# A change to a kernel

A Trainium2 kernel in raw Bass. Each change is traced through the code before it is run; then its result is given, and at the end why.

## The inputs

From the reference program:

~~~python
kernel_name = 'mk_cond_resid_d2_seqx_r8_08b205'
~~~

The reference program's inputs, by name, type and shape:

~~~text
x: float32 [128, 32, 256]
cond_2048: float32 [128, 256]
L0_cond_W_emb: float32 [256, 512]
L0_cond_b_emb: float32 [512]
L0_cond_g_norm: float32 [256]
L0_cond_W_qkv: float32 [256, 768]
L0_cond_g_q: float32 [16]
L0_cond_g_k: float32 [16]
L0_cond_W_out: float32 [256, 256]
L1_cond_W_ih: float32 [256, 768]
L1_cond_W_hh: float32 [256, 768]
L1_cond_b_ih: float32 [768]
L1_cond_b_hh: float32 [768]
~~~

## The kernel

This version passes the check below. Parts that the changes do not touch are left out, as marked.

~~~python
from contextlib import ExitStack
import concourse.bass as bass
from concourse import mybir
F32 = mybir.dt.float32
F32R = mybir.dt.float32r
ALU = mybir.AluOpType
ACT = mybir.ActivationFunctionType
AX_X = mybir.AxisListType.X
P = 128
B, T, D = 128, 32, 256
HEADS, DH = 16, 16
KC = D // P
GB = P // T
NG = B // GB
HC = HEADS // KC
PB = 32
NB = P // PB
KEY_STRIPS = ((0, 1), (1, 2), (3, 1))
BANK = 512
VW = DH + 1
RMS_EPS = 1e-6
SUM_SCALE_X = (4.0 / D) ** 0.5
SUM_SCALE_QK = (4.0 / DH) ** 0.5
LAG_QK = 3
PE_X2T, PE_V, PE_S, PE_PV, PE_QKT, PE_OUT, PE_XT, PE_QK = 11, 4, 7, 8, 5, 10, 2, 3
ACT_LN, ACT_V, ACT_X2T, ACT_QKT, ACT_EXP, ACT_SQX, ACT_SQK, ACT_OT, ACT_XN, ACT_XHAT = 1, 4, 11, 5, 7, 0, 3, 9, 2, 1
DVE_QKN, DVE_SS, DVE_OT, DVE_MAX, DVE_RCP, DVE_XMOD, DVE_RES, DVE_O, DVE_PT = 4, 3, 8, 6, 7, 1, 9, 7, 6
POOL_XN, POOL_KEYS, POOL_OT, POOL_XLO, POOL_NEWTON = 3, 6, 10, 3, 1
SP_V, SP_KEYS = 5, 6
UNROLL = 4
FIRST_INPUTS = 13
FIRST_NORMED = 4
# ... lines 33 to 38 stand in the diff
    nc: bass.Bass, x, cond, w_emb, b_emb, g_norm, w_qkv, g_q, g_k, w_out, w_ih, w_hh, b_ih, b_hh, out,
):
    ctx = ExitStack()
    with ctx:
        def sb(name, shape, dt=F32):
            return ctx.enter_context(nc.sbuf_tensor(name, shape, dt))
        def bank(name):
            return ctx.enter_context(nc.psum_tensor(name, [P, BANK], F32))
        def sem(name):
            return ctx.enter_context(nc.semaphore(name))
        ident = sb("ident", [P, P])
        stage_w = sb("stage_w", [P, KC, 3 * D])
        stage_wo = sb("stage_wo", [P, KC, D])
        w_emb_sb = sb("w_emb_sb", [P, KC, 2 * D])
        w_hh_sb = sb("w_hh_sb", [P, KC, 3 * D])
        wqkv_hi = sb("wqkv_hi", [P, KC, 3 * D], F32R)
        wqkv_lo = sb("wqkv_lo", [P, KC, 3 * D], F32R)
        wo_parts = sb("wo_parts", [P, 2, KC, D], F32R)
        wo_hi, wo_lo = wo_parts[:, 0, :, :], wo_parts[:, 1, :, :]
        pair_hi = wo_parts
        wih_hi = sb("wih_hi", [P, KC, 3 * D], F32R)
        wih_lo = sb("wih_lo", [P, KC, 3 * D], F32R)
        vec_rows = sb("vec_rows", [8, P])
        vec_cols = sb("vec_cols", [P, 8])
        bemb = vec_cols[:, 0:4]
        gnorm = vec_cols[:, 4:6]
        gq_col, gk_col = vec_cols[:, 6:7], vec_cols[:, 7:8]
        bemb1 = sb("bemb1", [P, KC])
        gqk = sb("gqk", [P, 1])
        head_rows = sb("head_rows", [P, P // DH])
        parity = sb("parity", [P, 2])
        gqk_parity = sb("gqk_parity", [P, 2])
        mod_scale = sb("mod_scale", [P, KC, NG, GB])
        mod_shift = sb("mod_shift", [P, KC, NG, GB])
        condT = sb("condT", [P, KC, B])
        h = sb("h", [P, 4, D])
        hT_hi = sb("hT_hi", [P, KC, B], F32R)
        hT_lo = sb("hT_lo", [P, KC, B], F32R)
        x2_rows = w_emb_sb[:, :, :].rearrange("p c (s d) -> p (c s) d", s=2)
        cond_sb = h[:, 3, :]
        x_in = sb("x_in", [P, NG, D + 1])
# ... lines 80 to 198 left out
        v_ready = sem("v_ready")
# ... lines 200 to 221 left out
        x2T_ps = sem("x2T_ps")
        x2T_ready = sem("x2T_ready")
# ... lines 224 to 246 left out
        def group(base, u, lag, count=NG):
            g = base + (u - lag)
            if isinstance(g, int) and not 0 <= g < count:
                return None
            return g
        def later(g, n):
            return not isinstance(g, int) or g >= n
# ... lines 254 to 265 left out
        def turn_is(base, u, number):
            return isinstance(base, int) and base + u == number
        def capped(g, n):
            return min(g + n, NG) if isinstance(g, int) else g + n
        def norm_item(base, u, lag):
            n = group(base, u, lag, NG + LAG_QK)
            return None if isinstance(n, int) and n < LAG_QK else n
        def norm_columns(n):
            return 0, (NS - 1 if isinstance(n, int) and not FIRST_NORMED <= n < NG else NS)
# ... lines 275 to 278 left out
        def pair_index(base, n):
            return (base // 4) * 2 + n if isinstance(base, int) else turn[0] * 2 + n
        def has_pair(base, n):
            return not isinstance(base, int) or base // 2 + n < T // 2
# ... lines 283 to 298 left out
        def _(sp):
# ... lines 300 to 322 left out
            def place_values(v, slot):
                sp.wait_ge(v_ready, v + 1)
                for b in range(2 if isinstance(v, int) and v in SHARED_VALUES else GB):
# ... lines 326 to 329 left out
            def place_keys(g, slot):
                sp.wait_ge(k_masked_ready, g + 1)
                strips = KEY_STRIPS[:-1] if isinstance(g, int) and g == NG - 1 else KEY_STRIPS
# ... lines 333 to 337 left out
            def body(base, u):
                if turn_is(base, u, SP_V):
                    place_values(0, 0)
                    place_values(1, 1)
                g = group(base, u, SP_KEYS)
                if g is not None:
                    place_keys(g, (u - SP_KEYS) % 2)
                if turn_is(base, u, SP_KEYS):
                    place_values(2, 2)
                v = group(base, u, SP_V)
                if v is not None and not (isinstance(v, int) and (v <= 2 or v >= NG - 3)):
                    place_values(v, (u - SP_V) % 4)
                v = group(base, u, SP_V + 1)
                if isinstance(v, int) and v >= NG - 3:
                    place_values(v, (u - SP_V - 1) % 4)
                if turn_is(base, u, SP_KEYS + 1):
# ... lines 354 to 382 left out
        def _(pool):
# ... lines 384 to 388 left out
            def mask_keys(k, slot):
# ... lines 390 to 392 left out
                if isinstance(k, int) and k == 0:
# ... lines 394 to 398 left out
            def shift(g, slot):
                pool.wait_ge(xmod_ready, g + 1)
                if isinstance(g, int) and g == 0:
# ... lines 402 to 425 left out
                    pool.wait_ge(w_ps, o - 1)
                pool.tensor_tensor(oT_lo[:, slot, :].rearrange("p (c b t) -> p b c t", c=KC, b=GB),
                                   oT[:, slot, :].rearrange("p (b c t) -> p b c t", c=KC, b=GB),
                                   oT_hi[:, slot, :].bitcast(F32).rearrange("p (c b t) -> p b c t", c=KC, b=GB),
                                   ALU.subtract).then_inc(oT_lo_ready, 1)
            def input_low_part(g, slot):
                pool.wait_ge(xn_hi_ready, g + 1)
                if later(g, 2):
                    pool.wait_ge(v_ps, g - 1)
                pool.tensor_tensor(xn_lo[:, slot, :], xn[:, slot, :], xn_hi[:, slot, :].bitcast(F32),
                                   ALU.subtract).then_inc(xn_lo_ready, 1)
            def newton(n, nslot):
                lo, hi = norm_columns(n)
                y0, a, b = rs0[:, nslot, lo:hi], newton_a[:, nslot, lo:hi], newton_b[:, nslot, lo:hi]
                pool.wait_ge(rs0_ready, n + 1)
                pool.tensor_tensor(a, y0, y0, ALU.mult).then_inc(newton_step, 1)
                pool.wait_ge(newton_step, (n - LAG_QK) * 3 + 1)
                pool.tensor_tensor(b, a, ss[:, nslot, lo:hi], ALU.mult).then_inc(newton_step, 1)
                pool.wait_ge(newton_step, (n - LAG_QK) * 3 + 2)
                pool.tensor_tensor(a, threes[:, lo:hi], b, ALU.subtract).then_inc(newton_step, 1)
                pool.wait_ge(newton_step, (n - LAG_QK) * 3 + 3)
                pool.tensor_tensor(rs[:, nslot, lo:hi], a, y0, ALU.mult).then_inc(rs_ready, 1)
            def body(base, u):
                g = group(base, u, POOL_XN)
                if g is not None:
                    shift(g, (u - POOL_XN) % 2)
                k = group(base, u, POOL_KEYS)
                if k is not None:
                    mask_keys(k, (u - POOL_KEYS) % 2)
                if turn_is(base, u, POOL_XLO + 1):
                    first_state()
                o = group(base, u, POOL_OT)
                if o is not None and not turn_is(base, u, NG - 1 + POOL_OT):
                    attention_low_part(o, (u - POOL_OT) % 2)
                g = group(base, u, POOL_XLO)
                if g is not None:
                    input_low_part(g, (u - POOL_XLO) % 2)
                n = norm_item(base, u, POOL_NEWTON)
                if n is not None:
                    newton(n, (u - POOL_NEWTON) % 2)
# ... lines 466 to 472 stand in the diff
            def state_weights(k, half):
                cols = slice(half * 3 * P, half * 3 * P + 3 * P)
                pool.wait_ge(whh_hi_ready, k + 1)
                pool.tensor_tensor(wqkv_lo[:, k, cols], w_hh_sb[:, k, cols], wqkv_hi[:, k, cols].bitcast(F32),
                                   ALU.subtract).then_inc(whh_lo_ready, 1)
            pool.memset(threes[:, :], 3.0).then_inc(threes_ready, 1)
            pool.memset(square_qk[:, :, DH:DH + 1], 4.0 * RMS_EPS).then_inc(eps_ready, 1)
            pool.memset(v_rows[:, :, :, DH:VW], 1.0).then_inc(ones_ready, 1)
            pool.memset(v_diag[:, :, :, :, :], 0.0).then_inc(ones_ready, 1)
            pool.wait_ge(threes_ready, 1)
            pool.wait_ge(ones_ready, 2)
            pool.wait_ge(qk_loaded[1], 16)
            pool.tensor_copy(wqkv_hi[:, 1, 0:2 * D], stage_w[:, 1, 0:2 * D]).then_inc(wqk_hi_ready[1], 1)
            pool.wait_ge(wqk_hi_ready[1], 1)
            pool.wait_ge(first_norm, 6)
            pool.tensor_tensor(wqkv_lo[:, 1, 0:2 * D], stage_w[:, 1, 0:2 * D], wqkv_hi[:, 1, 0:2 * D].bitcast(F32),
                               ALU.subtract).then_inc(wqk_ready, 1)
            pipeline(pool, body, NG - 1 + POOL_OT)
            pool.wait_ge(x2T_ready, NG)
            def high_pair(u, slot):
                pool.tensor_copy(pair_hi[:, slot, :, :], x2T_pair(u)).then_inc(pair_hi_ready, 1)
            def low_pair(u, slot):
                pool.wait_ge(pair_hi_ready, u + 1)
                pool.sem_inc(pair_high_seen, 1)
                pool.tensor_tensor(pair_lo[:, slot, :, :], x2T_pair(u), pair_hi[:, slot, :, :].bitcast(F32),
                                   ALU.subtract).then_inc(pair_lo_ready, 1)
            pool.wait_ge(pair_lo_ready, 1)
            high_pair(1, 1)
            low_pair(1, 1)
            def step(base, s):
                t = base + s
                for c in range(KC):
                    pool.wait_ge(z_ready[c], t + 1)
                    pool.tensor_tensor(zh[:, c, :], z_g[:, c, :], h[:, (s + 3) % 4, c * P:c * P + P],
                                       ALU.mult).then_inc(zh_ready[c], 1)
                if isinstance(t, int) and t == T - 1:
                    return
                pool.wait_ge(h_ready[0], t + 1)
                pool.wait_ge(h_ready[1], t + 1)
                pool.wait_ge(x2_loaded[s], 4 * base + 16)
# ... lines 513 to 521 left out
        def _(act):
# ... lines 523 to 558 left out
            def second_norms():
                second = slice(FIRST_PAIR, FIRST_NORMED)
                act.wait_ge(ssx_ready, FIRST_NORMED)
                act.activation(norm_first[:, 2, second], norm_first[:, 0, second], ACT.Ln).then_inc(ln_ready, LAG_QK)
                act.wait_ge(ln_ready, LAG_QK)
                act.activation(norm_first[:, 3, second], norm_first[:, 2, second], ACT.Exp, scale=-0.5)\
                   .then_inc(rs0_ready, LAG_QK)
# ... lines 566 to 574 left out
            def place_values(v, first, last):
                act.wait_ge(v_ready, v + 1)
# ... lines 577 to 608 left out
            def roots(n, nslot):
                lo, hi = norm_columns(n)
                act.wait_ge(ssqk_ready, n - LAG_QK + 1)
# ... lines 612 to 617 left out
            def values(v, slot):
# ... lines 619 to 621 left out
                act.copy(v_rows[:, slot, :, 0:DH], p_v.rearrange("p (h d) -> p h d", h=HEADS)).then_inc(v_ready, 1)
            def result(d):
                act.wait_ge(x2T_ps, d + 1)
                act.copy(x2T[:, :].rearrange("p (c t g b) -> p c t g b", c=KC, t=T, b=GB)[:, :, :, d, :],
                         p_x2T.rearrange("p (c b t) -> p c t b", c=KC, b=GB)).then_inc(x2T_ready, 1)
            def first_pair_columns():
                act.wait_ge(x2T_ready, NG - 1)
# ... lines 629 to 636 left out
            def store_results(o, slot):
                act.wait_ge(x2_ready, o + 1)
                groups = out_groups[:, bass.ds(o - 1, 2), :] if not isinstance(o, int) else out_groups[:, o - 1:o + 1, :]
                act.dma_start(groups, x2[:, slot - 1:slot + 1, :]).then_inc(x2_stored[slot // 2], 16)
            def queries_keys(g, slot):
                act.wait_ge(qkT_ps, g + 1)
                if later(g, 2):
                    act.wait_ge(k_masked_ready, g - 1)
                    act.wait_ge(s_ps, g - 1)
                act.copy(qkT[:, slot, :], p_qkT[:, :]).then_inc(qkT_ready, 1)
# ... lines 647 to 649 left out
            def input_squares(n, nslot):
                if isinstance(n, int):
# ... lines 652 to 654 left out
                        for loaded in x_loaded[FIRST_LOOPED // 4:]:
                            act.wait_ge(loaded, 16)
                act.wait_ge(ssx_ready, n)
                if later(n, LAG_QK + 2):
                    act.wait_ge(rs_ready, n - LAG_QK - 1)
                act.sem_inc(square_x_free, 1)
                act.activation(square_x[:, :], x_in[:, n, :], ACT.Square, scale=SUM_SCALE_X,
                               accum_out=ss[:, nslot, NS - 1:NS]).then_inc(ssx_ready, 1)
            def query_key_squares(g, slot):
                act.wait_ge(qk_ps, g + 1)
                if isinstance(g, int) and g == 0:
                    act.wait_ge(eps_ready, 2)
                act.activation(square_qk[:, :, 0:DH], p_qk[slot][:, :].rearrange("p (h d) -> p h d", d=DH), ACT.Square,
                               scale=SUM_SCALE_QK).then_inc(sq_ready, 1)
            def attention_high_part(g, slot):
                act.wait_ge(oT_ready, g + 1)
                if later(g, 2):
                    act.wait_ge(w_ps, g - 1)
                act.copy(oT_hi[:, slot, :].rearrange("p (c b t) -> p b c t", c=KC, b=GB),
                         oT[:, slot, :].rearrange("p (b c t) -> p b c t", c=KC, b=GB)).then_inc(oT_hi_ready, 1)
            def input_high_part(m, slot):
                act.wait_ge(xn_ready, m + 1)
                if later(m, 2):
                    act.wait_ge(v_ps, m - 1)
                act.copy(xn_hi[:, slot, :], xn[:, slot, :]).then_inc(xn_hi_ready, 1)
            def scaled_input(n, slot):
                first = isinstance(n, int) and n < FIRST_NORMED
                if first and n < FIRST_PAIR:
                    act.wait_ge(first_norm, 6)
                elif first:
                    act.wait_ge(second_norm, 4)
                else:
                    act.wait_ge(rs_ready, n - LAG_QK + 1)
                if later(n, 2):
                    act.wait_ge(xT_ps, n - 1)
                act.sem_inc(xhat_free, 1)
                act.activation(xhat[:, slot, :], x_in[:, n, 0:D], ACT.Copy,
                               scale=norm_first[:, 6, n:n + 1] if first else rs[:, slot, NS - 1:NS])\
                   .then_inc(xhat_ready, 1)
            def body(base, u):
# ... lines 695 to 700 stand in the diff
                if turn_is(base, u, NG - 1 + ACT_X2T):
                    act.wait_ge(gates_clear[1], 1)
                    set_gates(1)
# ... lines 704 to 715 stand in the diff
                    exponentials(g, (u - ACT_EXP) % 2)
                for c in range(KC):
                    if turn_is(base, u, NG + c):
                        gate_weights(c)
                n = group(base, u, ACT_SQX)
                if n is not None and later(n, FIRST_NORMED):
                    input_squares(n, (u - ACT_SQX) % 2)
                g = group(base, u, ACT_SQK)
                if g is not None:
                    query_key_squares(g, (u - ACT_SQK) % 2)
# ... lines 726 to 731 stand in the diff
                if m is not None:
                    input_high_part(m, (u - ACT_XN) % 2)
                n = group(base, u, ACT_XHAT)
                if n is not None and not turn_is(base, u, ACT_XHAT + 1):
                    scaled_input(n, (u - ACT_XHAT) % 2)
                if turn_is(base, u, ACT_XHAT):
                    shifts()
                    scaled_input(1, 1)
                    second_squares()
                for i in range(2 * KC):
                    if turn_is(base, u, GATE_LOADS + i):
                        load_gate_weights(i)
                if turn_is(base, u, ACT_XN):
                    second_norms()
                    value_weights()
                    first_state()
                for v in SHARED_VALUES:
# ... lines 749 to 755 stand in the diff
                for k in range(KC):
                    if turn_is(base, u, NG + ACT_V + k):
                        state_weights(k)
                if turn_is(base, u, NG - 3 + ACT_OT):
                    act.wait_ge(bias_ready, 1)
                    act.wait_ge(gates_clear[0], 1)
                    set_gates(0)
            pipeline(act, body, NG - 1 + ACT_X2T)
            def step(base, s):
                t = base + s
                e = s % 2
                if later(t, 1):
                    for c in range(KC):
                        act.wait_ge(hT_ps[c], t)
                        act.copy(hT_hi[:, c, :], hT_banks[c]).then_inc(hi_ready[c], 1)
                    if not (isinstance(t, int) and t == T - 1):
                        set_gates(1 - e)
                def reset_gate(c):
                    act.wait_ge(rz_ps[c], t + 1)
                    act.activation(r_g[:, c, :], rz_banks[e][:, c, 0:P], ACT.Sigmoid).then_inc(r_ready[c], 1)
                def update_gate(c):
                    act.activation(z_g[:, c, :], rz_banks[e][:, c, P:2 * P], ACT.Sigmoid).then_inc(z_ready[c], 1)
                def new_gate(c):
                    act.wait_ge(npre_ready[c], t + 1)
                    act.activation(n_g[:, c, :], npre[:, c, :], ACT.Tanh).then_inc(n_ready[c], 1)
                reset_gate(0)
                update_gate(0)
                reset_gate(1)
                new_gate(0)
                update_gate(1)
                new_gate(1)
            gru_steps(act, step)
            act.wait_ge(last_y_ready[1], 1)
            act.dma_start(out[:, T - 1, P:D], x2_rows[:, 3, P:D]).then_inc(out_done[3], 16)
        @block.vector
        def _(dve):
            dve.memset(operands[:, 0:KD], 0.0).then_inc(k_diag_clear, 1)
            dve.wait_ge(ident_ready, 1)
            dve.tensor_reduce(head_rows[:, :], ident[:, :].rearrange("p (h d) -> p h d", d=DH),
                              AX_X, ALU.add).then_inc(parity_step, 1)
# ... lines 796 to 825 left out
            def second_norms():
                second = [norm_first[:, i, FIRST_PAIR:FIRST_NORMED] for i in range(7)]
                dve.wait_ge(rs0_ready, LAG_QK)
# ... lines 829 to 856 left out
            def normalized(g, slot, nslot):
                dve.wait_ge(rs_ready, g + 1)
                if later(g, 2):
                    dve.wait_ge(qkT_ps, g - 1)
                dve.tensor_tensor(qkn[:, slot, :].rearrange("p (h d) -> p h d", d=DH),
                                  p_qk[slot][:, :].rearrange("p (h d) -> p h d", d=DH),
                                  rs[:, nslot, 0:2 * HEADS].unsqueeze(2).broadcast_to([P, 2 * HEADS, DH]),
                                  ALU.mult).then_inc(qkn_ready, 1)
# ... lines 865 to 882 left out
                dve.tensor_reduce(row_max[:, slot, :].rearrange("p (i h) -> p i h", i=2), s_heads, AX_X,
                                  ALU.max).then_inc(max_ready, 1)
            def shifted_scores(g, slot):
                dve.wait_ge(max_ready, g + 1)
                if later(g, 2):
                    dve.wait_ge(probsT_ready, g - 1)
                dve.tensor_tensor(logits[:, slot, :].rearrange("p (i h k) -> p i h k", i=2, k=T), s_heads,
                                  row_max[:, slot, :].rearrange("p (i h) -> p i h", i=2).unsqueeze(3)
                                  .broadcast_to([P, 2, HEADS // 2, T]),
                                  ALU.subtract).then_inc(logits_ready, 1)
            o_heads = p_o[:, 0:GB * HEADS // 4 * VW].rearrange("p (n f) -> p n f", f=VW)
            def reciprocals(o, slot):
                dve.wait_ge(o_ps, o + 1)
                dve.reciprocal(inv_sum[:, slot, :], o_heads[:, :, DH]).then_inc(inv_ready, 1)
            def attention_output(o, slot):
                dve.wait_ge(inv_ready, o + 1)
                dve.tensor_tensor(o_sb[:, slot, :].rearrange("p (n d) -> p n d", d=DH), o_heads[:, :, 0:DH],
                                  inv_sum[:, slot, :].unsqueeze(2).broadcast_to([P, HEADS, DH]),
                                  ALU.mult).then_inc(o_ready, 1)
            def modulated(g, slot):
                dve.wait_ge(xT_ps, g + 1)
                if isinstance(g, int) and g == 0:
                    dve.wait_ge(scale_ready, 1)
                if later(g, 2):
                    dve.wait_ge(xn_ready, g - 1)
                dve.tensor_tensor(xmod[:, slot, :].rearrange("p (c b t) -> p c b t", c=KC, b=GB),
                                  p_xT.rearrange("p (c b t) -> p c b t", c=KC, b=GB),
                                  mod_scale[:, :, g, :].unsqueeze(3).broadcast_to([P, KC, GB, T]),
                                  ALU.mult).then_inc(xmod_ready, 1)
            def residual(o, slot):
                dve.wait_ge(w_ps, o + 1)
                if later(o, 4):
                    dve.wait_ge(x2T_ps, o - 3)
                    dve.wait_ge(x2_stored[slot // 2], (o - slot) * 4)
                dve.tensor_tensor(x2[:, slot, :], p_w, x_in[:, o, 0:D], ALU.add).then_inc(x2_ready, 1)
            def probs_transposed(g, slot):
                dve.wait_ge(probs_ready, g + 1)
                if later(g, 2):
                    dve.wait_ge(o_ps, g - 1)
                dve.transpose(probsT[:, slot, :, :].rearrange("p h q -> p (h q)"), logits[:, slot, :])\
# ... lines 923 to 929 stand in the diff
                    sums_of_squares(g, u % 2)
                o = group(base, u, DVE_OT)
                if o is not None:
                    attention_transposed(o, (u - DVE_OT) % 2)
                g = group(base, u, DVE_MAX)
# ... lines 935 to 959 stand in the diff
                if turn_is(base, u, DVE_XMOD):
                    weights_and_gains()
                if turn_is(base, u, DVE_XMOD + 1):
                    second_norms()
                    value_weights()
                if turn_is(base, u, 5):
                    output_weights()
            pipeline(dve, body, NG - 1 + DVE_RES)
            def first_pair_low(columns, done):
                dve.tensor_tensor(pair_columns(pair_lo[:, 0, :, :])[:, :, :, columns],
                                  pair_columns(x2T_pair(0))[:, :, :, columns],
                                  pair_columns(pair_hi[:, 0, :, :].bitcast(F32))[:, :, :, columns],
                                  ALU.subtract).then_inc(done, 1)
            dve.wait_ge(first_pair_hi, 1)
            first_pair_low(slice(0, B - GB), first_pair_lo)
            dve.wait_ge(x2T_ready, NG)
            dve.wait_ge(pair_hi_ready, 1)
            first_pair_low(slice(B - GB, B), pair_lo_ready)
            def step(base, s):
                t = base + s
                e = s % 2
                hn, xn_gate = n_banks[e][:, 0:D], n_banks[e][:, D:2 * D]
                last = isinstance(t, int) and t == T - 1
                def cols(c):
                    return slice(c * P, c * P + P)
                def reset_state(c):
                    dve.wait_ge(r_ready[c], t + 1)
                    if c == 0:
                        dve.wait_ge(n_ps, t + 1)
                    dve.tensor_tensor(rh[:, c, :], hn[:, cols(c)], r_g[:, c, :], ALU.mult).then_inc(rh_ready[c], 1)
                def new_input(c):
                    dve.wait_ge(rh_ready[c], t + 1)
                    dve.tensor_tensor(npre[:, c, :], xn_gate[:, cols(c)], rh[:, c, :], ALU.add)\
                       .then_inc(npre_ready[c], 1)
                def kept_part(c):
                    dve.wait_ge(n_ready[c], t + 1)
                    dve.scalar_tensor_tensor(out=zn[:, c, :], in0=z_g[:, c, :], scalar=1.0, in1=n_g[:, c, :],
                                             op0=ALU.subtract, op1=ALU.mult).then_inc(zn_ready[c], 1)
                def new_state(c):
                    dve.wait_ge(zn_ready[c], t + 1)
                    dve.wait_ge(zh_ready[c], t + 1)
# ... lines 1001 to 1031 left out
        def _(pe):
# ... lines 1033 to 1086 left out
                    dst = tiles[i % len(tiles)]
                    last = pe.matmul(dst, xn_hi[:, 1, 0:P], xn_lo[:, :, :].rearrange("p s f -> p (s f)")[:, 0:dst.shape[1]],
                                     start=True, stop=True)
                return last
            def clear_gates(e):
                return unread_products([rz_banks[e][:, 0, :], rz_banks[e][:, 1, :], n_banks[e][:, :]], 3)
            def first_query_key_products():
                terms = [(xn_hi, wqkv_hi), (xn_hi, wqkv_lo), (xn_lo, wqkv_hi)]
                ready = [((xn_hi_ready, 1), (wqk_hi_ready[0], 1), (wqk_hi_ready[1], 1)), ((wqk_ready, KC),),
                         ((xn_lo_ready, 1),)]
                for i, (x_part, w_part) in enumerate(terms):
                    for signal, count in ready[i]:
                        pe.wait_ge(signal, count)
                    for c in range(KC):
                        last = pe.matmul(p_qk[0][:, :], x_part[:, 0, c * P:c * P + P], w_part[:, c, 0:2 * D],
                                         start=i + c == 0, stop=i + c == len(terms), skip_group_check=True)
                last.then_inc(qk_ps, 1)
            def query_key_products(g, slot):
                if isinstance(g, int) and g == 0:
                    first_query_key_products()
                    return
                pe.wait_ge(xn_lo_ready, g + 1)
                if later(g, 2):
                    pe.wait_ge(qkn_ready, g - 1)
                hi, lo = projection_input(slot)
                products(p_qk[slot][:, :], hi, lo, [wqkv_hi[:, c, 0:2 * D] for c in range(KC)],
                         [wqkv_lo[:, c, 0:2 * D] for c in range(KC)]).then_inc(qk_ps, 1)
            def first_value_projection():
                pe.wait_ge(wv_hi_ready, 1)
                terms = [(xn_hi, wqkv_hi), (xn_lo, wqkv_hi), (xn_hi, wqkv_lo)]
                for i, (x_part, w_part) in enumerate(terms):
                    if i == 2:
                        pe.wait_ge(wv_ready, 1)
                    for c in range(KC):
                        last = pe.matmul(p_v, x_part[:, 0, c * P:c * P + P], w_part[:, c, 2 * D:3 * D],
                                         start=i + c == 0, stop=i + c == len(terms), skip_group_check=True)
                last.then_inc(v_ps, 1)
            def value_projection(g, slot):
                if isinstance(g, int) and g == 0:
                    first_value_projection()
# ... lines 1127 to 1132 stand in the diff
            def input_transposes(g, slot):
                pe.wait_ge(xhat_ready, g + 1)
                if later(g, 1):
                    pe.wait_ge(xmod_ready, g)
                for c in range(KC):
                    last = pe.transpose(p_xT[:, c * P:c * P + P], xhat[:, slot, c * P:c * P + P], ident[:, :])
# ... lines 1139 to 1145 stand in the diff
                    last = pe.transpose(p_x2T[:, c * P:c * P + P], x2[:, slot, c * P:c * P + P], ident[:, :])
                last.then_inc(x2T_ps, 1)
            def query_key_transposes(g, slot):
                pe.wait_ge(qkn_ready, g + 1)
                if later(g, 1):
                    pe.wait_ge(qkT_ready, g)
                for m in range(2 * KC):
                    last = pe.transpose(p_qkT[:, m * P:m * P + P], qkn[:, slot, m * P:m * P + P], ident[:, :])
                last.then_inc(qkT_ps, 1)
            def scores(g, slot):
                pe.wait_ge(k_diag_ready[slot], spread(g, slot, len(KEY_STRIPS)))
                if later(g, 1):
                    pe.wait_ge(logits_ready, g)
                pe.sem_inc(scores_clear, 1)
                for c in range(KC):
                    for b in range(GB):
                        for i in range(2):
                            rows = slice(2 * PB * i, 2 * PB * i + 2 * PB)
                            last = pe.matmul(s_tiles[i][T * b:T * b + T, c * P:c * P + P]
                                             .rearrange("p (r n k) -> p n r k", r=2, k=T),
                                             qkT[rows, slot, c * P + T * b:c * P + T * b + T],
                                             k_diag[rows, slot, :, :, GB * c + b, :], start=True, stop=True)
                last.then_inc(s_ps, 1)
            def attention_products(g, slot, place):
                pe.wait_ge(probsT_ready, g + 1)
                pe.wait_ge(v_diag_ready[place], spread_by_four(g, place, GB))
                if later(g, 1):
                    pe.wait_ge(o_ready, g)
                for hq in range(HEADS // 4):
                    for j in range(4):
                        c, e = hq // 2, hq % 2
                        head = HC * c + 2 * j + e
                        column = HC * (j // 2) + NB * c + 2 * e + (0, 1, 1, 0)[j]
                        dst = p_o[32 * j:32 * j + 32, 0:GB * HEADS // 4 * VW]\
                            .rearrange("p (b n f) -> p b n f", b=GB, f=VW)[:, :, hq, :]
                        last = pe.matmul(dst, probsT[:, slot, column, :], v_diag[:, place, :, head, :],
                                         start=True, stop=True)
                last.then_inc(o_ps, 1)
            def output_projection(g, slot):
                if isinstance(g, int) and g == NG - 1:
                    pe.wait_ge(last_low, 1)
                else:
                    pe.wait_ge(oT_lo_ready, g + 1)
                pe.wait_ge(xmod_ready, capped(g, PE_OUT - PE_XT))
                if isinstance(g, int) and g == 0:
                    pe.wait_ge(wo_ready, 1)
                if later(g, 1):
                    pe.wait_ge(x2_ready, g)
                products(p_w, [oT_hi[:, slot, c * P:c * P + P] for c in range(KC)],
                         [oT_lo[:, slot, c * P:c * P + P] for c in range(KC)],
                         [wo_hi[:, c, :] for c in range(KC)], [wo_lo[:, c, :] for c in range(KC)])\
                    .then_inc(w_ps, 1)
            def body(base, u):
# ... lines 1199 to 1216 stand in the diff
                g = group(base, u, PE_QKT)
                if g is not None and not (isinstance(g, int) and g >= NG - 2):
                    query_key_transposes(g, (u - PE_QKT) % 2)
                if turn_is(base, u, NG - 1 + PE_OUT):
                    pe.wait_ge(logits_ready, NG)
                    pe.wait_ge(o_ready, NG)
                    clear_gates(1).then_inc(gates_clear[1], 1)
                g = group(base, u, PE_OUT)
                if g is not None:
                    output_projection(g, (u - PE_OUT) % 2)
                g = group(base, u, PE_XT)
                if g is not None:
                    input_transposes(g, (u - PE_XT) % 2)
                if turn_is(base, u, PE_QK):
                    keep_busy(p_qk[1], 9)
# ... lines 1232 to 1237 stand in the diff
                if turn_is(base, u, NG + PE_QKT):
                    pe.wait_ge(qkn_ready, NG)
                    pe.wait_ge(qkT_ready, NG)
                    unread_products([rz_banks[0][:, 0, :], rz_banks[0][:, 1, :]], 3)
                    clear_gates(0).then_inc(gates_clear[0], 1)
                if turn_is(base, u, NG + 2 + PE_QKT):
                    pe.wait_ge(rz_set, 1)
                    pe.wait_ge(n_set, 1)
                    for k in range(KC):
                        pe.wait_ge(lo_ready[k], 1)
                        for block in blocks:
                            state_low(0, block, k)
                if turn_is(base, u, NG + 3 + PE_QKT):
                    state_high_terms(wqkv_hi)
                if turn_is(base, u, NG + 4 + PE_QKT):
                    pe.wait_ge(whh_lo_ready, 4)
                    state_high_terms(wqkv_lo)
            blocks = (0, "n", 1)
            def state_high_terms(weights):
                for k in range(KC):
                    for block in blocks:
                        add_product(state_block(0, block), hT_hi[:, k, :], weights, k, block)
            pipeline(pe, body, NG - 1 + PE_X2T)
            unread_products([p_xTw[:, 0:D]], 4)
            pe.wait_ge(first_pair_hi, 1)
            pe.wait_ge(pair_hi_ready, 1)
            pe.wait_ge(wih_ready, 2 * KC)
            for block in blocks:
                for k in range(KC):
                    for term in range(2):
                        input_term(0, 0, block, k, term)
            pe.wait_ge(first_pair_lo, 1)
            pe.wait_ge(pair_lo_ready, 1)
            for block, done in zip(blocks, (rz_ps[0], n_ps, rz_ps[1])):
                for k in range(KC):
                    last = input_term(0, 0, block, k, 2)
                last.then_inc(done, 1)
            def step(base, s):
                t = base + s
                e, pair_slot = s % 2, s // 2
                if isinstance(t, int) and t == 0:
# ... lines 1279 to 1329 left out
~~~

## The check

Each version is built for the chip and then run in the instruction-level simulator with its race detector on. The run must end, and the outputs must be finite and agree with the reference within bounds. A version can fail by a data race, a semaphore race, a deadlock, NaN or inf, wrong values, a read of memory that it has not written, or a refusal by the build. The simulator fills memory that was never written with NaN and refuses most reads of bytes that still belong to an earlier tile.

## Change 1, to the kernel above

~~~diff
--- before.py
+++ after.py
@@ -33,6 +33,8 @@
 FIRST_PAIR = 2
 FIRST_LOOPED = 16
 GATE_LOADS = 11
+LATE_RESULTS = range(24, 28)
+LAST_TURNS = range(34, 39)
 SHARED_VALUES = (3, 4)
 FIRST_SPREAD = 7
 def adaptive_attention_gru(
@@ -466,7 +468,7 @@
                 if turn_is(base, u, NG + 5):
                     summed_biases()
                 for i in range(2 * KC):
-                    if turn_is(base, u, NG + (1, 3, 6, 6)[i]):
+                    if turn_is(base, u, NG + (1, 5, 6, 6)[i]):
                         gate_weights(i // 2, i % 2)
                     if turn_is(base, u, NG + (5, 6, 7, 7)[i]):
                         state_weights(i // 2, i % 2)
@@ -695,6 +697,8 @@
                 n = norm_item(base, u, ACT_LN)
                 if n is not None:
                     roots(n, (u - ACT_LN) % 2)
+                if turn_is(base, u, NG - 2 + ACT_QKT):
+                    queries_keys(NG - 2, (u - ACT_QKT) % 2)
                 v = group(base, u, ACT_V)
                 if v is not None:
                     values(v, (u - ACT_V) % 4)
@@ -704,12 +708,13 @@
                     first_pair_columns()
                     last_pair_columns()
                 d = group(base, u, ACT_X2T)
-                if d is not None:
+                late_result = isinstance(d, int) and d in LATE_RESULTS
+                if d is not None and not late_result:
                     result(d)
                     if (u - ACT_X2T) % 2 == 1:
                         store_results(d, (u - ACT_X2T) % 4)
                 g = group(base, u, ACT_QKT)
-                if g is not None:
+                if g is not None and not turn_is(base, u, NG - 2 + ACT_QKT):
                     queries_keys(g, (u - ACT_QKT) % 2)
                 g = group(base, u, ACT_EXP)
                 if g is not None:
@@ -726,6 +731,10 @@
                 g = group(base, u, ACT_OT)
                 if g is not None:
                     attention_high_part(g, (u - ACT_OT) % 2)
+                if late_result:
+                    result(d)
+                    if (u - ACT_X2T) % 2 == 1:
+                        store_results(d, (u - ACT_X2T) % 4)
                 if turn_is(base, u, NG - 2 + ACT_OT):
                     act.preload_act_table(ACT.Sigmoid)
                 m = group(base, u, ACT_XN)
@@ -749,7 +758,7 @@
                     if turn_is(base, u, v + ACT_V):
                         place_values(v, 2, GB)
                 for i in range(4):
-                    if turn_is(base, u, NG + i // 2):
+                    if turn_is(base, u, GATE_LOADS + 1 + i):
                         load_bias(i)
                 if turn_is(base, u, NG - 1 + ACT_QKT):
                     last_keys()
@@ -923,7 +932,7 @@
                    .then_inc(probsT_ready, 1)
             def body(base, u):
                 g = group(base, u, DVE_QKN)
-                if g is not None:
+                if g is not None and not turn_is(base, u, NG - 1 + DVE_QKN):
                     normalized(g, (u - DVE_QKN) % 2, (u - DVE_QKN + LAG_QK) % 2)
                 g = group(base, u, DVE_SS)
                 if g is not None:
@@ -935,25 +944,30 @@
                 if g is not None:
                     maxima(g, (u - DVE_MAX) % 2)
                     shifted_scores(g, (u - DVE_MAX) % 2)
+                if turn_is(base, u, NG - 2 + DVE_QKN):
+                    normalized(NG - 1, (NG - 1) % 2, (NG - 1 + LAG_QK) % 2)
                 o = group(base, u, DVE_RCP)
                 if o is not None:
                     reciprocals(o, (u - DVE_RCP) % 2)
                 g = group(base, u, DVE_XMOD)
                 if g is not None:
                     modulated(g, (u - DVE_XMOD) % 2)
-                last_attention = turn_is(base, u, NG - 1 + DVE_O)
-                if last_attention:
-                    attention_output(NG - 1, (u - DVE_O) % 2)
+                late_residual = isinstance(base, int) and base + u in LAST_TURNS
+                g = group(base, u, DVE_PT)
+                if late_residual:
+                    attention_output(base + u - DVE_O, (u - DVE_O) % 2)
+                    if g is not None:
+                        probs_transposed(g, (u - DVE_PT) % 2)
                 o = group(base, u, DVE_RES)
                 if o is not None:
                     residual(o, (u - DVE_RES) % 4)
                 if turn_is(base, u, NG - 1 + DVE_OT):
                     last_low_part((u - DVE_OT) % 2)
                 o = group(base, u, DVE_O)
-                if o is not None and not last_attention:
+                if o is not None and not late_residual:
                     attention_output(o, (u - DVE_O) % 2)
                 g = group(base, u, DVE_PT)
-                if g is not None:
+                if g is not None and not late_residual:
                     probs_transposed(g, (u - DVE_PT) % 2)
                 if turn_is(base, u, 0):
                     modulation()
@@ -1127,6 +1141,8 @@
                     return
                 if later(g, 1):
                     pe.wait_ge(v_ready, g)
+                if isinstance(g, int) and g == NG - 1:
+                    pe.wait_ge(x2T_ready, LATE_RESULTS[0])
                 hi, lo = projection_input(slot)
                 products(p_v, hi, lo, [wqkv_hi[:, c, 2 * D:3 * D] for c in range(KC)],
                          [wqkv_lo[:, c, 2 * D:3 * D] for c in range(KC)]).then_inc(v_ps, 1)
@@ -1139,7 +1155,7 @@
                 last.then_inc(xT_ps, 1)
             def result_transposes(d, slot):
                 pe.wait_ge(x2_ready, d + 1)
-                pe.wait_ge(v_ready, capped(d, PE_X2T - PE_V))
+                pe.wait_ge(v_ready, capped(d, PE_X2T - PE_V + (1 if isinstance(d, int) and d in LATE_RESULTS else 0)))
                 if later(d, 1):
                     pe.wait_ge(x2T_ready, d)
                 for c in range(KC):
@@ -1199,18 +1215,19 @@
                 if turn_is(base, u, PE_QK):
                     keep_busy(p_qk[1], 5)
                 d = group(base, u, PE_X2T)
-                if d is not None:
+                late_result = isinstance(d, int) and d in LATE_RESULTS
+                if d is not None and not late_result:
                     result_transposes(d, (u - PE_X2T) % 4)
                 g = group(base, u, PE_V)
                 if g is not None:
                     value_projection(g, (u - PE_V) % 2)
+                if turn_is(base, u, NG - 2 + PE_QKT):
+                    query_key_transposes(NG - 2, (u - PE_QKT) % 2)
+                g = group(base, u, PE_S)
+                if g is not None:
+                    scores(g, (u - PE_S) % 2)
                 if turn_is(base, u, NG - 1 + PE_QKT):
                     query_key_transposes(NG - 1, (u - PE_QKT) % 2)
-                g = group(base, u, PE_S)
-                if g is not None:
-                    scores(g, (u - PE_S) % 2)
-                if turn_is(base, u, NG - 2 + PE_QKT):
-                    query_key_transposes(NG - 2, (u - PE_QKT) % 2)
                 g = group(base, u, PE_PV)
                 if g is not None:
                     attention_products(g, (u - PE_PV) % 2, (u - PE_PV) % 4)
@@ -1232,6 +1249,8 @@
                 g = group(base, u, PE_QK)
                 if g is not None:
                     query_key_products(g, (u - PE_QK) % 2)
+                if late_result:
+                    result_transposes(d, (u - PE_X2T) % 4)
                 if turn_is(base, u, NG - 1 + PE_QKT):
                     pe.wait_ge(qkn_ready, NG - 1)
                     unread_products([rz_banks[0][:, 0, :]], 6)
~~~

### Trace

1. Hunks, in order.
- Constants: `LATE_RESULTS` = 24..27, `LAST_TURNS` = 34..38.
- Pool: `gate_weights(0, 1)` goes from turn 35 to 37.
- ACT: `queries_keys(30)` goes to the front of turn 35 (qkT slot 0, p_qkT). `result(24..27)` and their stores go after `attention_high_part` in turns 35..38. `load_bias` goes from turns 32, 33 to 12..15.
- DVE: `normalized(31)` goes from turn 35 to 34, after `shifted_scores(28)`. In turns 34..38 `attention_output` and `probs_transposed` precede `residual`.
- PE: `value_projection(31)` gains a wait on `x2T_ready` 24. Late transposes wait one `v_ready` more and move to the end of their turns. `query_key_transposes(30)` goes before `scores(28)`, and `query_key_transposes(31)` after `scores(29)`.

2. Static turns. Is each named turn a Python integer? `turn_is` at 11..14 (`GATE_LOADS + i`) and at 32, 33, 35 and 36 already existed. Slots come from `u`, so bases step by four, and 15 lies in the block 12..15 with 14. The pipeline helper is left out. `isinstance(d, int)` makes `late_result` false for a symbolic or absent `d`, and the name is assigned before both uses.

3. p_v against p_x2T. The crossed waits (`v_ready` in `result_transposes`, and now `x2T_ready` in `value_projection`) suggest one shared bank; the declarations are left out. Could PE write one half while ACT reads the other? At turn 35, `value_projection(31)` waits `v_ready` 31 and `x2T_ready` 24, so values(30) and result(23) have finished reading. The moved transposes(24) waits `capped(24, 8)` = 32, so values(31) has finished. Without the extra 1 it would have been 31. Items 25, 26 and 27 also cap at 32, and each waits `x2T_ready` d. The lost protection is replaced exactly.

4. Cycle there? ACT turn 34 runs values(30) and then result(23). PE turn 34 issues transposes(23) and then value 30, waiting `v_ready` 30. Both finish without PE turn 35. In ACT turn 35, values(31) precedes result(24), while PE issues value 31 before transposes(24). The orders agree.

5. `queries_keys(30)` early. It waits `qkT_ps` 31, `k_masked_ready` 29 and `s_ps` 29. PE turn 35 runs value 31, transposes(30), then scores(28). Transposes(30) needs `qkn_ready` 31, which is normalized(30) at the start of DVE turn 34, and `qkT_ready` 30 from ACT turn 34. Scores(28) needs `logits_ready` 28 from DVE turn 33 and keys 28, masked in Pool turn 34. None needs a later ACT step. The slot is free because `s_ps` 29 ends scores(28), the last reader of slot 0.

6. `normalized(31)` early. It waits `rs_ready` 32, from newton(34) in Pool turn 35, one turn ahead of DVE. Does that loop back?
- newton(34) needs roots(34), first in ACT turn 35, which needs `ssqk_ready` 32 from `sums_of_squares(31)`, already issued earlier in DVE turn 34.
- ACT turn 34 must drain. Squares(31) needs `qk_ps` 32, issued in PE turn 34 with `qkn_ready` 30. High part 25 needs `oT_ready` 26 from DVE turn 33. Exponentials(27) needs logits from DVE turn 33.
- Pool turn 35 first runs mask_keys(29), needing `qkT_ready` 30 from ACT turn 34, and low part 25, whose `oT_hi` also comes from ACT turn 34.
- PE turn 34 needs `o_ready` 26 and `probsT_ready` 27, from DVE turn 32.
No edge returns to DVE after this point.

7. Its slots: the old call at turn 35 gave (35−4)%2 = 1 and (35−4+3)%2 = 0. The new call gives 31%2 = 1 and 34%2 = 0, and newton(34) writes slot 34%2 = 0. `qkT_ps` 30 covers transposes(29), the previous reader of qkn slot 1. Turn 35's ordinary call is skipped, so `qkn_ready` still ends at 32.

8. DVE tail. At turn 34, reciprocals(27) waits `o_ps` 28 from PE turn 35, whose products(27) need `o_ready` 27 and `probsT_ready` 28, from DVE turn 33. Then probs_transposed(28) waits `probs_ready` 29, from exponentials(28) in ACT turn 35. That step follows roots, keys 30 and values(31), all closed above, and precedes the late result. Residual(25) comes after it and waits `w_ps` 26 from PE turn 35. That projection needs `x2_ready` 25 from DVE turn 33 and low part 25. Nothing before probs_transposed(28) needs residual(25).

9. Turns 35..38. Maxima(29) in DVE turn 35 waits scores(29), now ahead of transposes(31) in PE turn 36. PE reaches it after transposes(24), which needs only `x2_ready` 25, `v_ready` 32 and `x2T_ready` 24. PE turn 36 ends with transposes(25), needing `x2_ready` 26 (residual(25), DVE 34) and `x2T_ready` 25 (ACT 35). At turn 38 attention_output is item 31 and `g` is None, so no transpose repeats. Outside 34..38 the ordinary calls run, so items 0..31 occur once each.

10. x2 reuse. Residual(28) in DVE turn 37 waits `x2T_ps` 25 and `x2_stored[0]` at 28·4 = 112, seven stores, the seventh being store_results(25) in ACT turn 36. ACT turn 36 needs queries_keys(31) (`s_ps` 30), exponentials(29) (logits from DVE 35), `oT_ready` 28 from DVE turn 35, and transposes(25). None is residual(28). Residual(30) waits the store at turn 38, which needs residual(27) only. Both are satisfied.

11. Reuse of gate banks. PE turn 36 waits `qkn_ready` 31 before `rz_banks[0][:, 0, :]`, and turn 37 waits `qkn_ready` and `qkT_ready` 32. A normalized(31) issued earlier still counts as the 32nd. The waits at turn 41 are unchanged.

12. Pool weights. Old turns 33, 35, 38, 38 become 33, 37, 38, 38, keeping the order. At turn 37 state_weights(0, 0) precedes gate_weights(0, 1) and waits `whh_hi_ready` 1 from ACT turn 36. PE needs `wih_ready` only after the pipeline. Later writing adds no overlap with earlier readers in the printed lines.

13. `load_bias`. Does its destination still hold live data at turns 12..15? The function and buffer are left out. The printed consumer, `summed_biases` in Pool turn 37, still comes after. The printed lines show no clash.

14. Weighing. The two riskiest places are the shared p_v/p_x2T bank, closed by `pe.wait_ge(x2T_ready, LATE_RESULTS[0])` together with the `+1` in `capped`, and `normalized(31)` running ahead, closed by roots(34) standing first in ACT turn 35. The hidden `load_bias` destination leaves a residual chance of a race. The forecast is that the version passes.

Verdict before the run: it passes the check (chance of passing: 76 in 100).

### Result

The version passed the check. It also gave the right result on a Trainium2 chip.

## Why change 1 passed

A near version failed with a data race:

~~~text
PsumBankConflict: PSUM bank conflict (core 0): PE WRITE(bank1) and the earlier Activation READ(bank1) both use PSUM bank 1, partitions 0-31, and nothing orders them: the earlier instruction is Activation instruction #364 and engine PE is only synchronized with Activation instructions through #363.
Prior Instruction I-1776 : ACT TensorCopy wait:S[x2T_ps]>=24 out=[dt.float32@x2T_set+92:[[8192, 128], [128, 64], [1, 4]]] in=[dt.float32@bank1_set:[[512, 128], [128, 2], [1, 32], [32, 4]]]  update:S[x2T_ready]++1
[cut]
~~~

From that version to this one:

~~~diff
--- before.py
+++ after.py
@@ -35,5 +35,5 @@
 GATE_LOADS = 11
 LATE_RESULTS = range(24, 28)
-LAST_TURNS = range(34, 40)
+LAST_TURNS = range(34, 39)
 SHARED_VALUES = (3, 4)
 FIRST_SPREAD = 7
@@ -1142,4 +1142,6 @@
                 if later(g, 1):
                     pe.wait_ge(v_ready, g)
+                if isinstance(g, int) and g == NG - 1:
+                    pe.wait_ge(x2T_ready, LATE_RESULTS[0])
                 hi, lo = projection_input(slot)
                 products(p_v, hi, lo, [wqkv_hi[:, c, 2 * D:3 * D] for c in range(KC)],
~~~

The weakest place is PSUM bank 1, written by PE in turn 35. Before the change, `result_transposes(24)` stood ahead of `value_projection(31)` in that turn. Its `pe.wait_ge(x2T_ready, d)` with d = 24 kept PE behind `result(23)`, protecting the later write to `p_v` too. Moving the late transposes to the turn's end takes that wait away from the value products; their own `pe.wait_ge(v_ready, g)` reaches only `values(30)`, and ACT issues `result(23)` after it.

The near version shows the gap. The prior instruction, #364, waits `S[x2T_ps]>=24`, so it is `result(23)` reading bank 1; PE was ordered only through #363, likely `values(30)`. The PE instruction is not named; `value_projection(31)` is the likely one. The added `pe.wait_ge(x2T_ready, LATE_RESULTS[0])` waits for 24, the increment of that same copy.

The other line that differs removes a separate fault. With `range(34, 40)`, DVE turn 39 would call `attention_output(32)`, which waits `inv_ready` 33, while the 32 calls of `reciprocals` in the printed lines give only 32. That line orders nothing between PE and ACT at turn 35, and it is not what the message reports.

In the other direction, the `+1` in `capped` makes `result_transposes(24)` wait `v_ready` 32 instead of 31, so `values(31)` has finished reading.

The rule is in the message, two engines on one bank and partitions 0-31 with nothing ordering them. The Trainium skill's PSUM page likewise asks for a semaphore guard by bank and quadrant. The chip run was right for this version; the near version on a chip is not run.

The trace in hindsight. The forecast was right. Step 3 decided it, finding both directions of the shared bank.

Step 1, "Late transposes wait one `v_ready` more": only item 24 changes, 31 to 32; items 25, 26 and 27 wait 32 either way.

Step 1, "move to the end of their turns", and step 9, "PE turn 36 ends with transposes(25)": in PE turns 36 and 37 `unread_products`, and in turn 37 also `clear_gates(0)`, still follow the late transposes. Their waits are the ones step 11 covers.

Step 10, "needs residual(27) only": in ACT turn 38 the store also stands behind `exponentials(31)`, `attention_high_part(29)`, which waits `oT_ready` 30, and `result(27)`, which waits `x2T_ps` 28. DVE supplies its part by turn 37, before `residual(30)` in turn 39.

Step 3's bank sharing was inferred; the message shows ACT and PE meeting in bank 1. Steps 6 and 8 used left-out waits of `mask_keys` and `exponentials`, and step 13 the left-out `load_bias`; the pass shows no fault there.

To carry over. When an instruction is moved later on its engine, list the waits that went with it and check whether an instruction it used to precede relied on them, above all where both write one PSUM bank that another engine reads.
